# Conditional RMS-norm gated GELU feed-forward with ternary, token-quantised down projection

A Trainium2 kernel in raw Bass, and a series of changes to it. Each change is traced through the code, then its result is given.

The kernel walks 16 tiles of 512 tokens: on the compute engines tiles 0 and 1 are peeled, a `Fori` of 3 turns covers 4 tiles each, and the last two tiles are peeled again. Sync moves tiles through four `x_sb` slots, Scalar and Pool normalise, PE transposes and multiplies, and Vector scales, combines value and gate, and quantises. Up weights and activations are split into fp16 high and low parts with power-of-two scales that `comp` undoes, while down weights are clamped to ternary values in `dw_q`. Each engine runs its own instruction list, on the compute engines software-pipelined so that a step also prepares the next tile and finishes earlier ones. Only semaphores order the engines, and most of those used per tile count one kind of event over all tiles.

## The reference

~~~python
import numpy as np
import jax
import jax.numpy as jnp
def _softmax(x, axis=-1):
    return jax.nn.softmax(x, axis=axis)
def _gelu(x):
    return jax.nn.gelu(x, approximate=True)
def _silu(x):
    return jax.nn.silu(x)
def _sigmoid(x):
    return jax.nn.sigmoid(x)
def _layernorm(x, axis=-1, eps=1e-05):
    m = jnp.mean(x, axis=axis, keepdims=True)
    v = jnp.var(x, axis=axis, keepdims=True)
    return (x - m) / jnp.sqrt(v + eps)
def _scatter_add(tgt, idx, src, axis=0):
    return tgt.at[idx].add(src)
def _segment_sum(src, seg, n):
    return jax.ops.segment_sum(src, seg, n)
kernel_name = 'mk_cond_seq_d1_seqx_r4_0b3fc7'
def setup_inputs(seed: int=0):
    np.random.seed(seed)
    _w = jnp.asarray
    def _rec_inputs():
        import jax
        import jax.numpy as jnp
        _rk = jax.random.key(seed)
        x = -0.0003929 + 0.9999 * jax.random.normal(jax.random.fold_in(_rk, 1), (128, 64, 256), jnp.float32)
        _lenS = 64 - jax.random.randint(jax.random.fold_in(_rk, 7), (128,), 0, max(1, 64 // 4) + 1, jnp.int32)
        _lenS2 = 64 - jax.random.randint(jax.random.fold_in(_rk, 8), (128,), 0, max(1, 64 // 4) + 1, jnp.int32)
        cond_256 = -0.0209273 + 1.04763 * jax.random.normal(jax.random.fold_in(_rk, 11), (128, 64), jnp.float32)
        return (x, cond_256)
    x, cond_256 = _rec_inputs()
    def _L0_cond_setup():
        import jax, jax.numpy as jnp
        import numpy as np
        EPS = 1e-06
        def act_quant(x):
            scale = 127.0 / jnp.clip(jnp.max(jnp.abs(x), axis=-1, keepdims=True), 1e-05, None)
            return jnp.clip(jnp.round(x * scale), -128.0, 127.0) / scale
        def weight_quant(w):
            scale = 1.0 / jnp.clip(jnp.mean(jnp.abs(w)), 1e-05, None)
            return jnp.clip(jnp.round(w * scale), -1.0, 1.0) / scale
        key = jax.random.key(seed)
        k0, k1, k2, k3, k4 = jax.random.split(key, 5)
        B, S, D, FF, C = (4, 1024, 256, 1024, 64)
        return {'x': jax.random.normal(k0, (B, S, D), jnp.float32), 'cond': jax.random.normal(k1, (B, C), jnp.float32), 'norm_w': jax.random.normal(k2, (D, C), jnp.float32) * 0.02, 'up_w': jax.random.normal(k3, (2 * FF, D), jnp.float32) * 0.02, 'down_w': jax.random.normal(k4, (D, FF), jnp.float32) * 0.02}
    _L0_cond_all = _L0_cond_setup()
    _L0_cond_in = {k: v for k, v in _L0_cond_all.items() if k in ('norm_w', 'up_w', 'down_w')}
    del _L0_cond_all
    return {'x': x, 'cond_256': cond_256, 'L0_cond_norm_w': _L0_cond_in['norm_w'], 'L0_cond_up_w': _L0_cond_in['up_w'], 'L0_cond_down_w': _L0_cond_in['down_w']}
def reference(x, cond_256, L0_cond_norm_w, L0_cond_up_w, L0_cond_down_w):
    import jax
    import jax.numpy as jnp
    def _L0_cond_ref(x, cond, norm_w, up_w, down_w):
        import jax, jax.numpy as jnp
        import numpy as np
        EPS = 1e-06
        def act_quant(x):
            scale = 127.0 / jnp.clip(jnp.max(jnp.abs(x), axis=-1, keepdims=True), 1e-05, None)
            return jnp.clip(jnp.round(x * scale), -128.0, 127.0) / scale
        def weight_quant(w):
            scale = 1.0 / jnp.clip(jnp.mean(jnp.abs(w)), 1e-05, None)
            return jnp.clip(jnp.round(w * scale), -1.0, 1.0) / scale
        scale = cond @ norm_w.T + 1.0
        ms = jnp.mean(x * x, axis=-1, keepdims=True)
        h = x * (scale[:, None, :] * jax.lax.rsqrt(ms + EPS))
        u = h @ up_w.T
        val, gate = jnp.split(u, 2, axis=-1)
        h = val * jax.nn.gelu(gate, approximate=False)
        hq = h + jax.lax.stop_gradient(act_quant(h) - h)
        wq = down_w + jax.lax.stop_gradient(weight_quant(down_w) - down_w)
        y = hq @ wq.T
        return y + x
    x = _L0_cond_ref(x, cond_256, L0_cond_norm_w, L0_cond_up_w, L0_cond_down_w)
    return x
_drawn_inputs = setup_inputs
def setup_inputs(seed=0):
    import zlib
    import numpy as np
    out = dict(_drawn_inputs(seed))
    spreads = {}
    factors = {'cond_256': 8.0, 'L0_cond_norm_w': 8.0}
    for name, (base, spread) in spreads.items():
        noise = np.random.default_rng([zlib.crc32(name.encode()), seed]).standard_normal(out[name].shape)
        drawn = base * np.exp(spread * noise) if base else spread * noise
        out[name] = jnp.asarray(drawn.astype(out[name].dtype))
    for name, factor in factors.items():
        out[name] = (out[name] * factor).astype(out[name].dtype)
    return out
~~~

## The kernel

This version passes the check below.

~~~python
import concourse.bass as bass
from concourse import mybir
from contextlib import ExitStack
UNROLL = 4
class Tile:
    def __init__(self, place, turn=0):
        self.place, self.turn = place, turn
        self.t = UNROLL * turn + place
        self.par = place % 2
        self.slot = place % UNROLL
        self.loads = turn + place // UNROLL + 1
    def before(self, n):
        return Tile(self.place - n, self.turn)
    def after(self, n):
        return Tile(self.place + n, self.turn)
    def has_before(self, n):
        return not isinstance(self.turn, int) or self.t >= n
def cond_bitlinear_ffn(nc: bass.Bass, x, condT, norm_wT, up_w, down_wT, out):
    fp32, fp16, bf16 = mybir.dt.float32, mybir.dt.float16, mybir.dt.bfloat16
    int16, int32 = mybir.dt.int16, mybir.dt.int32
    ALU, ACT, AX = mybir.AluOpType, mybir.ActivationFunctionType, mybir.AxisListType
    P = 128
    B, S, D = x.shape
    C = condT.shape[0]
    FF = up_w.shape[0] // 2
    KD = D // P
    NF = FF // P
    TOK = 512
    NG = TOK // P
    NT = B * S // TOK
    BT = TOK // S
    SP_B = P // BT
    VAL, GATE = 0, 1
    HALF = NG // 2
    PAIRS = NF // 2
    PARTS = [(0, 2), (2, 4), (4, 6), (6, 8)]
    EPS = 1e-6
    QMIN = 1e-5
    TINY = 1e-30
    W_TOP, H_TOP = 2.0 ** 14, 2.0 ** 10
    EXP_BITS = 0x7F800000
    x_tiles = x.rearrange("b s d -> (b s) d").rearrange("(t p n) d -> t p (n d)", p=P, n=NG)
    out_tiles = out.rearrange("b s d -> (b s) d").rearrange("(t p n) d -> t p (n d)", p=P, n=NG)
    ctx = ExitStack()
    with ctx:
        def sb(name, shape, dt):
            return ctx.enter_context(nc.sbuf_tensor(name, shape, dt))
        def pb(name, shape, dt=fp32):
            return ctx.enter_context(nc.psum_tensor(name, shape, dt))
        def sem(name):
            return ctx.enter_context(nc.semaphore(name))
        ident = sb("ident", [P, P], fp32)
        ones = sb("ones", [P, P], fp32)
        half_neg = sb("half_neg", [P, NG], fp32)
        eps = sb("eps", [P, NG], fp32)
        cond_sb = sb("cond_sb", [C, B], fp32)
        norm_sb = sb("norm_sb", [C, D], fp32)
        scaleT = sb("scaleT", [P, KD, B], fp32)
        smax = sb("smax", [P, 1], fp32)
        stop = sb("stop", [1, 4], fp32)
        spow = sb("spow", [P, 1], fp32)
        srec = sb("srec", [P, 1], fp32)
        w_nat = sb("w_nat", [P, NF, 2, D], fp32)
        wmax = sb("wmax", [P, NF, 2], fp32)
        wpow = sb("wpow", [P, NF, 2], fp32)
        wrec = sb("wrec", [P, NF, 2], fp32)
        comp = sb("comp", [P, NF, 2], fp32)
        w_hi = sb("w_hi", [P, NF, 2, KD, P], fp16)
        w_lo = sb("w_lo", [P, NF, 2, KD, P], fp16)
        table = sb("table", [P, 1], fp32)
        dw = sb("dw", [P, NF, D], fp32)
        dw_abs = sb("dw_abs", [P, NF, D], bf16)
        dw_int = sb("dw_int", [P, NF, D], int16)
        dw_q = sb("dw_q", [P, NF, D], bf16)
        dsum = sb("dsum", [P, 1], fp32)
        dmean = sb("dmean", [P, 1], fp32)
        drec = sb("drec", [P, 1], fp32)
        dmean127 = sb("dmean127", [P, 1], fp32)
        x_sb = sb("x_sb", [P, UNROLL, NG * D], fp32)
        squares_out = sb("squares_out", [P, NG, D], fp32)
        msq = sb("msq", [P, NG], fp32)
        msq_eps = sb("msq_eps", [P, NG], fp32)
        rms = sb("rms", [P, NG], fp32)
        xr = sb("xr", [P, NG, D], fp32)
        hT = sb("hT", [P, KD, TOK], fp32)
        h_hi = sb("h_hi", [P, 2, KD, TOK], fp16)
        h_lo = sb("h_lo", [P, 2, KD, TOK], fp16)
        gel = sb("gel", [P, 2, TOK], fp32)
        act_h = sb("act_h", [P, 2, NF, TOK], fp32)
        amax = sb("amax", [P, 2, TOK], fp32)
        amax_part = sb("amax_part", [P, len(PARTS), TOK], fp32)
        tmax = sb("tmax", [P, NG], fp32)
        tclip = sb("tclip", [P, NG], fp32)
        trec = sb("trec", [P, NG], fp32)
        qscale = sb("qscale", [P, NG], fp32)
        deq = sb("deq", [P, 2, NG], fp32)
        q_int = sb("q_int", [P, NF, TOK], int16)
        q_bf = sb("q_bf", [P, NF, TOK], bf16)
        y_sc = sb("y_sc", [P, 2, HALF * D], fp32)
        y_out = sb("y_out", [P, 2, NG * D], fp32)
        ps_gate = [pb(f"ps_gate{i}", [P, TOK]) for i in range(2)]
        ps_val = [pb(f"ps_val{i}", [P, TOK]) for i in range(2)]
        ps_xT = pb("ps_xT", [P, TOK])
        ps_mT = pb("ps_mT", [P, TOK])
        ps_sc = pb("ps_sc", [P, TOK])
        ps_y = pb("ps_y", [P, HALF * D])
        cond_loaded = sem("cond_loaded")
        w_loaded = [sem(f"w_loaded{c}") for c in range(NF)]
        dw_loaded = sem("dw_loaded")
        x_loaded = [sem(f"x_loaded{i}") for i in range(UNROLL)]
        y_stored = [sem(f"y_stored{i}") for i in range(2)]
        const_ready = sem("const_ready")
        rms_step = sem("rms_step")
        rms_ready = sem("rms_ready")
        hi_ready = sem("hi_ready")
        lo_ready = sem("lo_ready")
        y_summed = sem("y_summed")
        setup_step = sem("setup_step")
        wrec_ready = sem("wrec_ready")
        wsplit_ready = sem("wsplit_ready")
        smax_ready = sem("smax_ready")
        spow_ready = sem("spow_ready")
        comp_ready = sem("comp_ready")
        dsum_ready = sem("dsum_ready")
        dw_ready = sem("dw_ready")
        hT_ready = sem("hT_ready")
        h_ready = sem("h_ready")
        amax_ready = sem("amax_ready")
        part_ready = sem("part_ready")
        tmax_ready = sem("tmax_ready")
        tscale_step = sem("tscale_step")
        qscale_ready = sem("qscale_ready")
        qint_ready = sem("qint_ready")
        drec_ready = sem("drec_ready")
        y_last_summed = sem("y_last_summed")
        table_ready = sem("table_ready")
        dwint_ready = sem("dwint_ready")
        wscaled_ready = sem("wscaled_ready")
        whi_ready = sem("whi_ready")
        msq_ready = sem("msq_ready")
        xr_ready = sem("xr_ready")
        gelu_ready = sem("gelu_ready")
        q_ready = sem("q_ready")
        y_scaled = sem("y_scaled")
        wT_ready = sem("wT_ready")
        scale_ready = sem("scale_ready")
        smaxT_ready = sem("smaxT_ready")
        spowB_ready = sem("spowB_ready")
        dtotal_ready = sem("dtotal_ready")
        xT_ready = sem("xT_ready")
        gate_ready = sem("gate_ready")
        val_ready = sem("val_ready")
        amaxT_ready = sem("amaxT_ready")
        qscaleB_ready = sem("qscaleB_ready")
        y_ready = sem("y_ready")
        y_last_ready = sem("y_last_ready")
        W_BANKS = [ps_mT, ps_sc, ps_y]
        X0_BANKS = [ps_xT, ps_gate[1]]
        LAST_BANKS = ps_gate + ps_val
        W_AHEAD = 2
        W_GROUPS = [(0, 1), (1, 2), (2, 4), (4, 6), (6, 8)]
        GROUPS_FIRST = 3
        def group_of(c):
            return [g for g, (lo, hi) in enumerate(W_GROUPS) if lo <= c < hi][0]
        TURNS = (NT - 4) // UNROLL
        assert (NT - 4) % UNROLL == 0 and TURNS >= 1
        block = ctx.enter_context(nc.Block())
        @block.sync
        def _(sp):
            sp.dma_start(cond_sb[:, :], condT).then_inc(cond_loaded, 16)
            sp.dma_start(norm_sb[:, :], norm_wT).then_inc(cond_loaded, 16)
            sp.dma_start(x_sb[:, 0, :], x_tiles[0, :, :]).then_inc(x_loaded[0], 16)
            w_chunks = up_w.rearrange("(s c p) d -> c p s d", s=2, p=P)
            for c in range(NF):
                sp.dma_start(w_nat[:, c, :, :], w_chunks[c, :, :, :]).then_inc(w_loaded[c], 16)
            sp.dma_start(x_sb[:, 1, :], x_tiles[1, :, :]).then_inc(x_loaded[1], 16)
            sp.dma_start(dw[:, :, :], down_wT.rearrange("(f p) d -> p f d", p=P)).then_inc(dw_loaded, 16)
            for t in range(2, UNROLL):
                sp.dma_start(x_sb[:, t, :], x_tiles[t, :, :]).then_inc(x_loaded[t], 16)
            def store_and_load(tile, load=True):
                sp.wait_ge(y_summed, 2 * tile.t + 2)
                sp.dma_start(out_tiles[bass.ds(tile.t, 1), :, :].rearrange("t p m -> p t m"),
                             y_out[:, tile.par:tile.par + 1, :]).then_inc(y_stored[tile.par], 16)
                if load:
                    sp.dma_start(x_sb[:, tile.slot:tile.slot + 1, :],
                                 x_tiles[bass.ds(tile.t + UNROLL, 1), :, :].rearrange("t p m -> p t m"))\
                        .then_inc(x_loaded[tile.slot], 16)
            with sp.Fori(0, NT // UNROLL - 1) as turn:
                for place in range(UNROLL):
                    store_and_load(Tile(place, turn))
            for t in range(NT - UNROLL, NT - 1):
                store_and_load(Tile(t), load=False)
            last = Tile(NT - 1)
            for half in range(2):
                cols = slice(half * HALF * D, (half + 1) * HALF * D)
                sp.wait_ge(y_last_summed, (half + 1) * HALF)
                sp.dma_start(out_tiles[last.t, :, cols], y_out[:, last.par, cols]).then_inc(y_stored[last.par], 16)
            sp.wait_ge(y_stored[0], 16 * (NT // 2))
            sp.wait_ge(y_stored[1], 16 * (NT // 2 + 1))
        @block.gpsimd
        def _(pool):
            nc.gpsimd.memset(ones[:, :], 1.0).then_inc(const_ready, 1)
            nc.gpsimd.memset(half_neg[:, :], -0.5).then_inc(const_ready, 1)
            nc.gpsimd.memset(eps[:, :], EPS).then_inc(const_ready, 1)
            nc.gpsimd.memset(ident[:, :], 0.0).then_inc(const_ready, 1)
            pool.wait_ge(const_ready, 4)
            nc.gpsimd.affine_select(out=ident[:, :], in_=ident[:, :], compare_op=ALU.not_equal, fill=1.0,
                                    base=0, pattern=[[-1, P]], channel_multiplier=1).then_inc(const_ready, 1)
            def rms_prep(tile):
                pool.wait_ge(msq_ready, tile.t + 1)
                nc.gpsimd.tensor_tensor(msq_eps[:, :], msq[:, :], eps[:, :], ALU.add).then_inc(rms_step, 1)
                pool.wait_ge(rms_step, tile.t + 1)
                nc.gpsimd.tensor_tensor(rms[:, :], msq_eps[:, :], half_neg[:, :], ALU.pow).then_inc(rms_ready, 1)
            def w_scale(c):
                pool.wait_ge(wrec_ready, group_of(c) + 1)
                nc.gpsimd.tensor_tensor(w_nat[:, c, :, :], w_nat[:, c, :, :],
                                        wrec[:, c, :].unsqueeze(2).broadcast_to([P, 2, D]), ALU.mult)\
                    .then_inc(wscaled_ready, 1)
            def low_part(tile, k):
                if k == 0 and tile.has_before(2):
                    pool.wait_ge(val_ready, NF * (tile.t - 1))
                pool.wait_ge(hi_ready, KD * tile.t + k + 1)
                nc.gpsimd.tensor_tensor(h_lo[:, tile.par, k, :], hT[:, k, :], h_hi[:, tile.par, k, :],
                                        ALU.subtract).then_inc(lo_ready, 1)
            def sum_y(tile, half):
                if half == 0 and tile.has_before(2):
                    pool.wait_ge(y_stored[tile.par], 8 * (tile.t - tile.par))
                pool.wait_ge(y_scaled, 2 * tile.t + half + 1)
                cols = slice(half * HALF * D, (half + 1) * HALF * D)
                nc.gpsimd.tensor_tensor(y_out[:, tile.par, cols], y_sc[:, half, :], x_sb[:, tile.slot, cols],
                                        ALU.add).then_inc(y_summed, 1)
            def step(tile, post=True, prep=True, old=True):
                if prep:
                    rms_prep(tile.after(1))
                if old:
                    sum_y(tile.before(2), 1)
                if prep:
                    for k in range(KD):
                        low_part(tile.after(1), k)
                if post:
                    sum_y(tile.before(1), 0)
            rms_prep(Tile(0))
            w_scale(0)
            w_scale(1)
            for k in range(KD):
                low_part(Tile(0), k)
            w_scale(2)
            w_scale(3)
            rms_prep(Tile(1))
            for c in range(4, NF):
                w_scale(c)
            for k in range(KD):
                low_part(Tile(1), k)
            step(Tile(1), old=False)
            with pool.Fori(0, TURNS) as turn:
                for j in range(UNROLL):
                    step(Tile(2 + j, turn))
            step(Tile(NT - 2))
            step(Tile(NT - 1), prep=False)
            sum_y(Tile(NT - 2), 1)
        @block.scalar
        def _(act):
            def squares(tile):
                if tile.has_before(1):
                    act.wait_ge(rms_ready, tile.t)
                act.wait_ge(x_loaded[tile.slot], 16 * tile.loads)
                for n in range(NG):
                    ins = nc.scalar.activation(squares_out[:, n, :], x_sb[:, tile.slot, n * D:(n + 1) * D], ACT.Square,
                                               scale=D ** -0.5, accum_out=msq[:, n:n + 1])
                ins.then_inc(msq_ready, 1)
            def scale_x(tile):
                if tile.has_before(1):
                    act.wait_ge(xT_ready, KD * tile.t)
                act.wait_ge(rms_ready, tile.t + 1)
                for n in range(NG):
                    ins = nc.scalar.activation(xr[:, n, :], x_sb[:, tile.slot, n * D:(n + 1) * D],
                                               ACT.Copy, scale=rms[:, n:n + 1])
                ins.then_inc(xr_ready, 1)
            def high_part(tile, k):
                if k == 0 and tile.has_before(2):
                    act.wait_ge(val_ready, NF * (tile.t - 1))
                    act.wait_ge(lo_ready, KD * (tile.t - 1))
                act.wait_ge(hT_ready, KD * tile.t + k + 1)
                nc.scalar.copy(h_hi[:, tile.par, k, :], hT[:, k, :]).then_inc(hi_ready, 1)
            def w_high(c):
                act.wait_ge(wT_ready, c + 1)
                nc.scalar.copy(w_hi[:, c, :, :, :].rearrange("p s k f -> p (s k f)"), W_BANKS[c % 3][:, :])\
                    .then_inc(whi_ready, 1)
            def gelu(tile, c):
                n = NF * tile.t + c
                if tile.has_before(1) or c >= 2:
                    act.wait_ge(h_ready, n - 1)
                if not tile.has_before(1):
                    act.wait_ge(comp_ready, group_of(c) + 1)
                act.wait_ge(gate_ready, n + 1)
                nc.scalar.activation(gel[:, c % 2, :], ps_gate[c % 2][:, :], ACT.Gelu,
                                     scale=comp[:, c, GATE:GATE + 1]).then_inc(gelu_ready, 1)
            def cast_q(tile, j):
                if tile.has_before(1):
                    act.wait_ge(y_ready, 2 * tile.t)
                act.wait_ge(qint_ready, PAIRS * tile.t + j + 1)
                nc.scalar.copy(q_bf[:, 2 * j:2 * j + 2, :], q_int[:, 2 * j:2 * j + 2, :]).then_inc(q_ready, 1)
            def scale_y(tile, half):
                if tile.has_before(1):
                    act.wait_ge(y_summed, 2 * tile.t + half - 1)
                act.wait_ge(y_ready, 2 * tile.t + half + 1)
                for g in range(HALF):
                    n = half * HALF + g
                    ins = nc.scalar.activation(y_sc[:, half, g * D:(g + 1) * D], ps_y[:, g * D:(g + 1) * D],
                                               ACT.Copy, scale=deq[:, tile.par, n:n + 1])
                ins.then_inc(y_scaled, 1)
            def step(tile, up=True, post=True, prep=True, old=True, first=False, second=False):
                for c in range(NF):
                    if c == 0 and old:
                        scale_y(tile.before(2), 1)
                    if c == NF - 1 and post:
                        scale_y(tile.before(1), 0)
                    if up:
                        gelu(tile, c)
                    if c == 0 and prep:
                        squares(tile.after(1))
                    if c == 1 and prep:
                        scale_x(tile.after(1))
                    if post:
                        for j in {2: [0], 3: [1, 2], 5: [3]}.get(c, []):
                            cast_q(tile.before(1), j)
                    if first and c + W_AHEAD < NF:
                        w_high(c + W_AHEAD)
                    if first and c == NF - 2:
                        act.wait_ge(dw_loaded, 16)
                        nc.scalar.activation(dw_abs[:, :, :], dw[:, :, :], ACT.Abs, accum_out=dsum[:, :])\
                            .then_inc(dsum_ready, 1)
                    if second and c == 0:
                        act.wait_ge(drec_ready, 1)
                        nc.scalar.activation(dw_int[:, :, :], dw[:, :, :], ACT.Copy, scale=drec[:, 0:1])\
                            .then_inc(dwint_ready, 1)
                    if c in (4, 6) and prep:
                        high_part(tile.after(1), (c - 4) // 2)
            act.wait_ge(const_ready, 2)
            nc.scalar.activation(table[:, :], half_neg[:, 0:1], ACT.Gelu).then_inc(table_ready, 1)
            squares(Tile(0))
            scale_x(Tile(0))
            w_high(0)
            for k in range(KD):
                high_part(Tile(0), k)
            w_high(1)
            step(Tile(0), post=False, old=False, first=True)
            step(Tile(1), old=False, second=True)
            with act.Fori(0, TURNS) as turn:
                for j in range(UNROLL):
                    step(Tile(2 + j, turn))
            step(Tile(NT - 2))
            step(Tile(NT - 1), prep=False)
            scale_y(Tile(NT - 2), 1)
            for j in range(PAIRS):
                cast_q(Tile(NT - 1), j)
        @block.vector
        def _(dve):
            count = [0]
            def chain(ins):
                count[0] += 1
                ins.then_inc(setup_step, 1)
                dve.wait_ge(setup_step, count[0])
            def scale_power(dst, src, top):
                chain(nc.vector.tensor_scalar(dst, src, TINY, 1.0 / top, ALU.max, ALU.mult))
                chain(nc.vector.tensor_scalar(dst.bitcast(int32), dst.bitcast(int32), EXP_BITS, None,
                                              ALU.bitwise_and))
            def w_scales(g):
                lo, hi = W_GROUPS[g]
                for c in range(lo, hi):
                    dve.wait_ge(w_loaded[c], 16)
                    ins = nc.vector.tensor_reduce(wmax[:, c, :], w_nat[:, c, :, :], AX.X, ALU.max,
                                                  apply_absolute_value=True)
                chain(ins)
                scale_power(wpow[:, lo:hi, :], wmax[:, lo:hi, :], W_TOP)
                nc.vector.reciprocal(wrec[:, lo:hi, :], wpow[:, lo:hi, :]).then_inc(wrec_ready, 1)
            def compensation(g):
                lo, hi = W_GROUPS[g]
                nc.vector.tensor_scalar(comp[:, lo:hi, :], wpow[:, lo:hi, :], spow[:, 0:1], None, ALU.mult)\
                    .then_inc(comp_ready, 1)
            def w_low(c):
                dve.wait_ge(whi_ready, c + 1)
                nc.vector.tensor_tensor(w_lo[:, c, :, :, :].rearrange("p s k f -> p (s k f)"), W_BANKS[c % 3][:, :],
                                        w_hi[:, c, :, :, :].rearrange("p s k f -> p (s k f)"), ALU.subtract)\
                    .then_inc(wsplit_ready, 1)
            def cond_scale():
                dve.wait_ge(scale_ready, 1)
                chain(nc.vector.tensor_scalar(scaleT[:, :, :], ps_xT[:, 0:KD * B].rearrange("p (k b) -> p k b", k=KD),
                                              1.0, None, ALU.add))
                nc.vector.tensor_reduce(smax[:, :], scaleT[:, :, :], AX.XY, ALU.max,
                                        apply_absolute_value=True).then_inc(smax_ready, 1)
            def cond_power():
                dve.wait_ge(smaxT_ready, 1)
                chain(nc.vector.tensor_reduce(stop[:, 0:1], ps_val[0][0:1, 0:P], AX.X, ALU.max))
                chain(nc.vector.tensor_scalar(stop[:, 1:2], stop[:, 0:1], TINY, 1.0 / H_TOP, ALU.max, ALU.mult))
                nc.vector.tensor_scalar(stop[:, 2:3].bitcast(int32), stop[:, 1:2].bitcast(int32), EXP_BITS, None,
                                        ALU.bitwise_and).then_inc(spow_ready, 1)
            def cond_apply():
                dve.wait_ge(spowB_ready, 1)
                chain(nc.vector.tensor_copy(spow[:, :], ps_val[1][:, 0:1]))
                chain(nc.vector.reciprocal(srec[:, :], spow[:, :]))
                chain(nc.vector.tensor_scalar(scaleT[:, :, :], scaleT[:, :, :], srec[:, 0:1], None, ALU.mult))
            def down_weight_mean():
                dve.wait_ge(dtotal_ready, 1)
                chain(nc.vector.tensor_scalar(dmean[:, :], ps_sc[:, 0:1], 1.0 / (D * FF), QMIN, ALU.mult, ALU.max))
                nc.vector.reciprocal(drec[:, :], dmean[:, :]).then_inc(drec_ready, 1)
                chain(nc.vector.tensor_scalar(dmean127[:, :], dmean[:, :], 1.0 / 127.0, None, ALU.mult))
            def ternary_down_weights():
                dve.wait_ge(dwint_ready, 1)
                nc.vector.tensor_scalar(dw_q[:, :, :], dw_int[:, :, :], 1.0, -1.0, ALU.min, ALU.max)\
                    .then_inc(dw_ready, 1)
            def scale_hT(tile, k):
                if tile.has_before(1):
                    dve.wait_ge(lo_ready, KD * (tile.t - 1) + k + 1)
                dve.wait_ge(xT_ready, KD * tile.t + k + 1)
                bank = X0_BANKS[k] if not tile.has_before(1) else ps_xT
                s = scaleT[:, k, bass.ds(BT * tile.t, BT)]
                s = s.unsqueeze(1).unsqueeze(3).broadcast_to([P, NG, BT, SP_B])
                nc.vector.tensor_tensor(hT[:, k, :].rearrange("p (n b s) -> p n b s", n=NG, b=BT),
                                        bank[:, :].rearrange("p (n b s) -> p n b s", n=NG, b=BT),
                                        s, ALU.mult).then_inc(hT_ready, 1)
            def combine(tile, c):
                n = NF * tile.t + c
                if not tile.has_before(1):
                    dve.wait_ge(comp_ready, group_of(c) + 1)
                dve.wait_ge(gelu_ready, n + 1)
                dve.wait_ge(val_ready, n + 1)
                nc.vector.scalar_tensor_tensor(act_h[:, tile.par, c, :], ps_val[c % 2][:, :], comp[:, c, VAL:VAL + 1],
                                               gel[:, c % 2, :], ALU.mult, ALU.mult).then_inc(h_ready, 1)
            def part_max(tile, i):
                lo, hi = PARTS[i]
                dve.wait_ge(h_ready, NF * tile.t + hi)
                nc.vector.tensor_reduce(amax_part[:, i, :], act_h[:, tile.par, lo:hi, :].rearrange("p c t -> p t c"),
                                        AX.X, ALU.max, apply_absolute_value=True).then_inc(part_ready, 1)
                if i > 0:
                    so_far = amax_part[:, 0, :] if i == 1 else amax[:, tile.par, :]
                    if i > 1:
                        dve.wait_ge(amax_ready, (len(PARTS) - 1) * tile.t + i - 1)
                    dve.wait_ge(part_ready, len(PARTS) * tile.t + i + 1)
                    nc.vector.tensor_tensor(amax[:, tile.par, :], so_far, amax_part[:, i, :], ALU.max)\
                        .then_inc(amax_ready, 1)
            def token_scales(tile):
                dve.wait_ge(amaxT_ready, tile.t + 1)
                nc.vector.tensor_reduce(tmax[:, :], ps_mT[:, :].rearrange("p (n f) -> p n f", n=NG), AX.X,
                                        ALU.max).then_inc(tmax_ready, 1)
                dve.wait_ge(tmax_ready, tile.t + 1)
                nc.vector.tensor_scalar(tclip[:, :], tmax[:, :], QMIN, None, ALU.max).then_inc(tscale_step, 1)
                dve.wait_ge(tscale_step, 2 * tile.t + 1)
                nc.vector.reciprocal(trec[:, :], tclip[:, :]).then_inc(tscale_step, 1)
                nc.vector.tensor_scalar(deq[:, tile.par, :], tclip[:, :], dmean127[:, 0:1], None, ALU.mult)
                dve.wait_ge(tscale_step, 2 * tile.t + 2)
                nc.vector.tensor_scalar(qscale[:, :], trec[:, :], 127.0, None, ALU.mult).then_inc(qscale_ready, 1)
            def quantise(tile, j):
                if tile.has_before(1):
                    dve.wait_ge(q_ready, PAIRS * (tile.t - 1) + j + 1)
                dve.wait_ge(qscaleB_ready, tile.t + 1)
                nc.vector.tensor_tensor(q_int[:, 2 * j:2 * j + 2, :], act_h[:, tile.par, 2 * j:2 * j + 2, :],
                                        ps_sc[:, :].unsqueeze(1).broadcast_to([P, 2, TOK]), ALU.mult)\
                    .then_inc(qint_ready, 1)
            def step(tile, up=True, post=True, prep=True, first=False, second=False):
                for c in range(NF):
                    if up:
                        combine(tile, c)
                    if first and c + W_AHEAD < NF:
                        w_low(c + W_AHEAD)
                    if first and c + GROUPS_FIRST < len(W_GROUPS):
                        w_scales(c + GROUPS_FIRST)
                        compensation(c + GROUPS_FIRST)
                    if c == 0 and post:
                        token_scales(tile.before(1))
                    if post:
                        for j in {1: [0], 2: [1, 2], 4: [3]}.get(c, []):
                            quantise(tile.before(1), j)
                    if second and c == 4:
                        ternary_down_weights()
                    if c in (3, 5) and prep:
                        scale_hT(tile.after(1), (c - 3) // 2)
                    if c % 2 == 1 and up:
                        part_max(tile, c // 2)
            cond_scale()
            w_scales(0)
            cond_power()
            w_scales(1)
            cond_apply()
            w_low(0)
            for k in range(KD):
                scale_hT(Tile(0), k)
            compensation(0)
            compensation(1)
            w_scales(2)
            compensation(2)
            w_low(1)
            step(Tile(0), post=False, first=True)
            down_weight_mean()
            step(Tile(1), second=True)
            with dve.Fori(0, TURNS) as turn:
                for j in range(UNROLL):
                    step(Tile(2 + j, turn))
            step(Tile(NT - 2))
            step(Tile(NT - 1), prep=False)
            last = Tile(NT - 1)
            token_scales(last)
            for j in range(PAIRS):
                quantise(last, j)
            dve.wait_ge(y_stored[last.par], 8 * (last.t - last.par))
            for n in range(NG):
                dve.wait_ge(y_last_ready, n + 1)
                cols = slice(n * D, (n + 1) * D)
                nc.vector.scalar_tensor_tensor(y_out[:, last.par, cols], LAST_BANKS[n][:, 0:D],
                                               deq[:, last.par, n:n + 1], x_sb[:, last.slot, cols],
                                               ALU.mult, ALU.add).then_inc(y_last_summed, 1)
        @block.tensor
        def _(pe):
            def transpose_x(tile, k):
                if k == 0:
                    pe.wait_ge(xr_ready, tile.t + 1)
                if tile.has_before(1):
                    pe.wait_ge(hT_ready, KD * tile.t + k)
                bank = ps_xT if tile.has_before(1) else X0_BANKS[k]
                for n in range(NG):
                    ins = nc.tensor.transpose(bank[:, n * P:(n + 1) * P], xr[:, n, k * P:(k + 1) * P], ident[:, :])
                ins.then_inc(xT_ready, 1)
            def transpose_w(c):
                pe.wait_ge(wscaled_ready, c + 1)
                if c >= 3:
                    pe.wait_ge(wsplit_ready, c - 2)
                for s in (VAL, GATE):
                    for k in range(KD):
                        col = (s * KD + k) * P
                        ins = nc.tensor.transpose(W_BANKS[c % 3][:, col:col + P], w_nat[:, c, s, k * P:(k + 1) * P],
                                                  ident[:, :])
                ins.then_inc(wT_ready, 1)
            def project(bank, tile, c, s, first):
                for k in range(KD):
                    if first:
                        pe.wait_ge(hi_ready, KD * tile.t + k + 1)
                    nc.tensor.matmul(bank, w_hi[:, c, s, k, :], h_hi[:, tile.par, k, :], start=(k == 0), stop=False)
                    nc.tensor.matmul(bank, w_lo[:, c, s, k, :], h_hi[:, tile.par, k, :], start=False, stop=False)
                for k in range(KD):
                    if first:
                        pe.wait_ge(lo_ready, KD * tile.t + k + 1)
                    ins = nc.tensor.matmul(bank, w_hi[:, c, s, k, :], h_lo[:, tile.par, k, :], start=False,
                                           stop=(k == KD - 1))
                return ins
            def up_chunk(tile, c):
                n = NF * tile.t + c
                later = tile.has_before(1) or c >= 2
                if later:
                    pe.wait_ge(gelu_ready, n - 1)
                project(ps_gate[c % 2][:, :], tile, c, GATE, c == 0).then_inc(gate_ready, 1)
                if later:
                    pe.wait_ge(h_ready, n - 1)
                project(ps_val[c % 2][:, :], tile, c, VAL, False).then_inc(val_ready, 1)
            def transpose_amax(tile):
                pe.wait_ge(amax_ready, (len(PARTS) - 1) * (tile.t + 1))
                if tile.has_before(1):
                    pe.wait_ge(tmax_ready, tile.t)
                for n in range(NG):
                    ins = nc.tensor.transpose(ps_mT[:, n * P:(n + 1) * P], amax[:, tile.par, n * P:(n + 1) * P],
                                              ident[:, :])
                ins.then_inc(amaxT_ready, 1)
            def spread_qscale(tile):
                pe.wait_ge(qscale_ready, tile.t + 1)
                if tile.has_before(1):
                    pe.wait_ge(qint_ready, PAIRS * tile.t)
                for n in range(NG):
                    ins = nc.tensor.transpose(ps_sc[:, n * P:(n + 1) * P], qscale[:, n:n + 1].broadcast_to([P, P]),
                                              ident[:, :])
                ins.then_inc(qscaleB_ready, 1)
            def down(tile, half):
                if half == 0 and not tile.has_before(1):
                    pe.wait_ge(dw_ready, 1)
                if half == 0:
                    pe.wait_ge(q_ready, PAIRS * (tile.t + 1))
                if half == 1 or tile.has_before(1):
                    pe.wait_ge(y_scaled, 2 * tile.t + half)
                for g in range(HALF):
                    n = half * HALF + g
                    for f in range(NF):
                        ins = nc.tensor.matmul(ps_y[:, g * D:(g + 1) * D], q_bf[:, f, n * P:(n + 1) * P],
                                               dw_q[:, f, :], start=(f == 0), stop=(f == NF - 1))
                ins.then_inc(y_ready, 1)
            def step(tile, up=True, post=True, prep=True, first=False):
                for c in range(NF):
                    if first:
                        pe.wait_ge(wsplit_ready, c + 1)
                    if up:
                        up_chunk(tile, c)
                    if first and c + W_AHEAD < NF:
                        transpose_w(c + W_AHEAD)
                    if c == 0 and post:
                        transpose_amax(tile.before(1))
                    if c == 1 and post:
                        spread_qscale(tile.before(1))
                    if c == 2 and prep:
                        transpose_x(tile.after(1), 0)
                    if c == 4 and prep:
                        transpose_x(tile.after(1), 1)
                    if c >= NF - 2 and post:
                        down(tile.before(1), c - (NF - 2))
            pe.wait_ge(const_ready, 5)
            pe.wait_ge(cond_loaded, 32)
            for k in range(KD):
                ins = nc.tensor.matmul(ps_xT[:, k * B:(k + 1) * B], norm_sb[:, k * P:(k + 1) * P], cond_sb[:, :],
                                       start=True, stop=True)
            ins.then_inc(scale_ready, 1)
            pe.wait_ge(smax_ready, 1)
            nc.tensor.transpose(ps_val[0][0:1, 0:P], smax[:, :], ident[:, :]).then_inc(smaxT_ready, 1)
            pe.wait_ge(spow_ready, 1)
            nc.tensor.matmul(ps_val[1][:, 0:1], ones[0:1, :], stop[:, 2:3], start=True, stop=True)\
                .then_inc(spowB_ready, 1)
            transpose_w(0)
            for k in range(KD):
                transpose_x(Tile(0), k)
            transpose_w(1)
            step(Tile(0), post=False, first=True)
            pe.wait_ge(dsum_ready, 1)
            nc.tensor.matmul(ps_sc[:, 0:1], ones[:, :], dsum[:, :], start=True, stop=True).then_inc(dtotal_ready, 1)
            step(Tile(1))
            with pe.Fori(0, TURNS) as turn:
                for j in range(UNROLL):
                    step(Tile(2 + j, turn))
            step(Tile(NT - 2))
            step(Tile(NT - 1), prep=False)
            last = Tile(NT - 1)
            transpose_amax(last)
            spread_qscale(last)
            pe.wait_ge(gelu_ready, NF * NT)
            pe.wait_ge(h_ready, NF * NT)
            for j in range(PAIRS):
                pe.wait_ge(q_ready, PAIRS * last.t + j + 1)
                for n in range(NG):
                    for f in range(2 * j, 2 * j + 2):
                        ins = nc.tensor.matmul(LAST_BANKS[n][:, 0:D], q_bf[:, f, n * P:(n + 1) * P], dw_q[:, f, :],
                                               start=(f == 0), stop=(f == NF - 1))
                    if j == PAIRS - 1:
                        ins.then_inc(y_last_ready, 1)
def kernel(x, cond_256, L0_cond_norm_w, L0_cond_up_w, L0_cond_down_w):
    import numpy as _np
    import concourse.bacc as _bacc
    from concourse import mybir as _mybir
    from concourse.bass_utils import run_bass_kernel_spmd as _run
    nc = _bacc.Bacc("TRN2", target_bir_lowering=False, num_devices=1)
    laid_out = {
        "x": _np.ascontiguousarray(x),
        "condT": _np.ascontiguousarray(_np.asarray(cond_256).T),
        "norm_wT": _np.ascontiguousarray(_np.asarray(L0_cond_norm_w).T),
        "up_w": _np.ascontiguousarray(L0_cond_up_w),
        "down_wT": _np.ascontiguousarray(_np.asarray(L0_cond_down_w).T),
    }
    args = [nc.dram_tensor(name, a.shape, _mybir.dt.from_np(a.dtype), kind="ExternalInput").ap()
            for name, a in laid_out.items()]
    out = nc.dram_tensor("out", laid_out["x"].shape, _mybir.dt.float32, kind="ExternalOutput").ap()
    cond_bitlinear_ffn(nc, *args, out)
    r = _run(nc, [laid_out], core_ids=[0])
    return r.results[0]["out"]
~~~

## The check

Each version is built for the chip and then run in the instruction-level simulator with its race detector on. The run must end, and the outputs must be finite and agree with the reference within bounds. A version can fail by a data race (a PSUM bank conflict among them), a semaphore race, a deadlock, NaN or inf, wrong values, a read of memory that it has not written, or a refusal by the build. The simulator fills memory that was never written with NaN and refuses most reads of bytes that still belong to an earlier tile.

## Change 1, to the kernel above

~~~diff
--- before.py
+++ after.py
@@ -212,7 +212,8 @@
                 pool.wait_ge(rms_step, tile.t + 1)
                 nc.gpsimd.tensor_tensor(rms[:, :], msq_eps[:, :], half_neg[:, :], ALU.pow).then_inc(rms_ready, 1)
             def w_scale(c):
-                pool.wait_ge(wrec_ready, group_of(c) + 1)
+                group = [g for g, (lo, hi) in enumerate(W_GROUPS) if lo <= c < hi][0]
+                pool.wait_ge(wrec_ready, group + 1)
                 nc.gpsimd.tensor_tensor(w_nat[:, c, :, :], w_nat[:, c, :, :],
                                         wrec[:, c, :].unsqueeze(2).broadcast_to([P, 2, D]), ALU.mult)\
                     .then_inc(wscaled_ready, 1)
@@ -239,25 +240,28 @@
                         low_part(tile.after(1), k)
                 if post:
                     sum_y(tile.before(1), 0)
+            w_scale(0)
             rms_prep(Tile(0))
-            w_scale(0)
             w_scale(1)
+            w_scale(2)
             for k in range(KD):
                 low_part(Tile(0), k)
-            w_scale(2)
             w_scale(3)
             rms_prep(Tile(1))
             for c in range(4, NF):
                 w_scale(c)
             for k in range(KD):
                 low_part(Tile(1), k)
+            pool.wait_ge(dwint_ready, 1)
+            nc.gpsimd.tensor_scalar(dw_q[:, :, :], dw_int[:, :, :], 1.0, -1.0, ALU.min, ALU.max).then_inc(dw_ready, 1)
             step(Tile(1), old=False)
             with pool.Fori(0, TURNS) as turn:
                 for j in range(UNROLL):
                     step(Tile(2 + j, turn))
             step(Tile(NT - 2))
             step(Tile(NT - 1), prep=False)
-            sum_y(Tile(NT - 2), 1)
+            step(Tile(NT), prep=False)
+            step(Tile(NT + 1), prep=False, post=False)
         @block.scalar
         def _(act):
             def squares(tile):
@@ -290,8 +294,6 @@
                 n = NF * tile.t + c
                 if tile.has_before(1) or c >= 2:
                     act.wait_ge(h_ready, n - 1)
-                if not tile.has_before(1):
-                    act.wait_ge(comp_ready, group_of(c) + 1)
                 act.wait_ge(gate_ready, n + 1)
                 nc.scalar.activation(gel[:, c % 2, :], ps_gate[c % 2][:, :], ACT.Gelu,
                                      scale=comp[:, c, GATE:GATE + 1]).then_inc(gelu_ready, 1)
@@ -463,52 +465,39 @@
                         combine(tile, c)
                     if first and c + W_AHEAD < NF:
                         w_low(c + W_AHEAD)
-                    if first and c + GROUPS_FIRST < len(W_GROUPS):
-                        w_scales(c + GROUPS_FIRST)
-                        compensation(c + GROUPS_FIRST)
                     if c == 0 and post:
                         token_scales(tile.before(1))
                     if post:
                         for j in {1: [0], 2: [1, 2], 4: [3]}.get(c, []):
                             quantise(tile.before(1), j)
-                    if second and c == 4:
-                        ternary_down_weights()
                     if c in (3, 5) and prep:
                         scale_hT(tile.after(1), (c - 3) // 2)
                     if c % 2 == 1 and up:
                         part_max(tile, c // 2)
+            w_scales(0)
             cond_scale()
-            w_scales(0)
+            w_scales(1)
             cond_power()
-            w_scales(1)
+            w_scales(2)
             cond_apply()
             w_low(0)
             for k in range(KD):
                 scale_hT(Tile(0), k)
-            compensation(0)
-            compensation(1)
-            w_scales(2)
-            compensation(2)
             w_low(1)
+            for g in range(GROUPS_FIRST, len(W_GROUPS)):
+                w_scales(g)
+            for g in range(len(W_GROUPS)):
+                compensation(g)
+            dve.wait_ge(comp_ready, len(W_GROUPS))
             step(Tile(0), post=False, first=True)
             down_weight_mean()
-            step(Tile(1), second=True)
+            step(Tile(1))
             with dve.Fori(0, TURNS) as turn:
                 for j in range(UNROLL):
                     step(Tile(2 + j, turn))
             step(Tile(NT - 2))
             step(Tile(NT - 1), prep=False)
-            last = Tile(NT - 1)
-            token_scales(last)
-            for j in range(PAIRS):
-                quantise(last, j)
-            dve.wait_ge(y_stored[last.par], 8 * (last.t - last.par))
-            for n in range(NG):
-                dve.wait_ge(y_last_ready, n + 1)
-                cols = slice(n * D, (n + 1) * D)
-                nc.vector.scalar_tensor_tensor(y_out[:, last.par, cols], LAST_BANKS[n][:, 0:D],
-                                               deq[:, last.par, n:n + 1], x_sb[:, last.slot, cols],
-                                               ALU.mult, ALU.add).then_inc(y_last_summed, 1)
+            step(Tile(NT), up=False, prep=False)
         @block.tensor
         def _(pe):
             def transpose_x(tile, k):
~~~

This change moves the down-weight clamp to Pool, gathers every `w_scales` and `compensation` call before the first step, drops `gelu`'s wait on `comp_ready`, and replaces Vector's closing block and Pool's last `sum_y` with generic steps. Two things are to be checked: whether `y_scaled` and `y_last_summed` receive every increment that `sum_y` and the final stores wait for, and whether each first-tile `gelu` reads `comp` after `compensation` writes it.

Scalar calls `scale_y` once in its step for tile 1, twice in each step for tiles 2 to 15, and once in `scale_y(Tile(NT - 2), 1)`: 30 increments of `y_scaled`. Pool's `step(Tile(NT), prep=False)` reaches `sum_y` for tile 15, half 0, which waits for 2·15 + 0 + 1 = 31. The only line that raised `y_last_summed` is deleted, while Sync waits for 2. Both waits starve, but only at the last tile.

`gelu(Tile(0), 0)` now waits only for `gate_ready` at 1. PE's first `project` needs `wsplit_ready` 1, `hi_ready` 2 and `lo_ready` 2, which on Vector go back to `w_low(0)` and the two `scale_hT(Tile(0), k)` calls.

`compensation(0)` stands behind those, after `w_low(1)`, which itself waits for Scalar's last copy before `gelu`, and after `w_scales(3)` and `w_scales(4)` with four `w_loaded` waits and four reductions. `dve.wait_ge(comp_ready, len(W_GROUPS))` holds Vector alone. Scalar therefore reads `comp[:, c, GATE:GATE + 1]` unwritten, in tile 0, long before the starved waits are met.

Verdict: it reads memory that it has not written, or goes out of bounds.

Result: the version read memory that it had not written, or went out of bounds.

~~~text
RuntimeError: Attempt to read data for sbuf tensor comp (id: 21) accessed memory that's uninitialized
~~~

## Change 2, to the kernel above

~~~diff
--- before.py
+++ after.py
@@ -160,8 +160,6 @@
         W_AHEAD = 2
         W_GROUPS = [(0, 1), (1, 2), (2, 4), (4, 6), (6, 8)]
         GROUPS_FIRST = 3
-        def group_of(c):
-            return [g for g, (lo, hi) in enumerate(W_GROUPS) if lo <= c < hi][0]
         TURNS = (NT - 4) // UNROLL
         assert (NT - 4) % UNROLL == 0 and TURNS >= 1
         block = ctx.enter_context(nc.Block())
@@ -212,7 +210,8 @@
                 pool.wait_ge(rms_step, tile.t + 1)
                 nc.gpsimd.tensor_tensor(rms[:, :], msq_eps[:, :], half_neg[:, :], ALU.pow).then_inc(rms_ready, 1)
             def w_scale(c):
-                pool.wait_ge(wrec_ready, group_of(c) + 1)
+                group = [g for g, (lo, hi) in enumerate(W_GROUPS) if lo <= c < hi][0]
+                pool.wait_ge(wrec_ready, group + 1)
                 nc.gpsimd.tensor_tensor(w_nat[:, c, :, :], w_nat[:, c, :, :],
                                         wrec[:, c, :].unsqueeze(2).broadcast_to([P, 2, D]), ALU.mult)\
                     .then_inc(wscaled_ready, 1)
@@ -242,9 +241,9 @@
             rms_prep(Tile(0))
             w_scale(0)
             w_scale(1)
+            w_scale(2)
             for k in range(KD):
                 low_part(Tile(0), k)
-            w_scale(2)
             w_scale(3)
             rms_prep(Tile(1))
             for c in range(4, NF):
@@ -290,8 +289,6 @@
                 n = NF * tile.t + c
                 if tile.has_before(1) or c >= 2:
                     act.wait_ge(h_ready, n - 1)
-                if not tile.has_before(1):
-                    act.wait_ge(comp_ready, group_of(c) + 1)
                 act.wait_ge(gate_ready, n + 1)
                 nc.scalar.activation(gel[:, c % 2, :], ps_gate[c % 2][:, :], ACT.Gelu,
                                      scale=comp[:, c, GATE:GATE + 1]).then_inc(gelu_ready, 1)
@@ -344,6 +341,7 @@
             for k in range(KD):
                 high_part(Tile(0), k)
             w_high(1)
+            act.wait_ge(comp_ready, len(W_GROUPS))
             step(Tile(0), post=False, old=False, first=True)
             step(Tile(1), old=False, second=True)
             with act.Fori(0, TURNS) as turn:
@@ -421,8 +419,6 @@
                                         s, ALU.mult).then_inc(hT_ready, 1)
             def combine(tile, c):
                 n = NF * tile.t + c
-                if not tile.has_before(1):
-                    dve.wait_ge(comp_ready, group_of(c) + 1)
                 dve.wait_ge(gelu_ready, n + 1)
                 dve.wait_ge(val_ready, n + 1)
                 nc.vector.scalar_tensor_tensor(act_h[:, tile.par, c, :], ps_val[c % 2][:, :], comp[:, c, VAL:VAL + 1],
@@ -463,9 +459,6 @@
                         combine(tile, c)
                     if first and c + W_AHEAD < NF:
                         w_low(c + W_AHEAD)
-                    if first and c + GROUPS_FIRST < len(W_GROUPS):
-                        w_scales(c + GROUPS_FIRST)
-                        compensation(c + GROUPS_FIRST)
                     if c == 0 and post:
                         token_scales(tile.before(1))
                     if post:
@@ -485,11 +478,13 @@
             w_low(0)
             for k in range(KD):
                 scale_hT(Tile(0), k)
-            compensation(0)
-            compensation(1)
             w_scales(2)
-            compensation(2)
             w_low(1)
+            for g in range(GROUPS_FIRST, len(W_GROUPS)):
+                w_scales(g)
+            for g in range(len(W_GROUPS)):
+                compensation(g)
+            dve.wait_ge(comp_ready, len(W_GROUPS))
             step(Tile(0), post=False, first=True)
             down_weight_mean()
             step(Tile(1), second=True)
~~~

This change runs all `w_scales` and `compensation` calls before the first step, replaces the per-group `comp_ready` waits with one on each reading engine, and moves `w_scale(2)` ahead of `low_part(Tile(0), k)`. Two things are to be checked: whether `wrec_ready` can reach 3 without needing `lo_ready` from tile 0, and whether both `comp_ready` waits precede every read of `comp` by `gelu` and `combine`.

Pool's `w_scale(2)` has group index 2 and waits for `wrec_ready` at 3, and `low_part(Tile(0), k)`, which raises `lo_ready`, now stands behind it. Ahead of `w_scales(2)` Vector has `w_low(0)` and two `scale_hT(Tile(0), k)` calls. `w_low(0)` needs Pool's `rms_prep(Tile(0))` and `w_scale(0)`, PE's `transpose_w(0)` and Scalar's `w_high(0)`; both Pool calls precede `w_scale(2)`. `scale_hT` skips its `lo_ready` wait, since `tile.has_before(1)` is false for tile 0. The `cond_` calls wait for PE's opening matmuls and transpose, which need nothing from `low_part`. `w_scales(2)` adds two `w_loaded` waits and Vector's own `setup_step` chain, so `wrec_ready` reaches 3 without `lo_ready`.

Five `compensation` calls raise `comp_ready` to 5. `act.wait_ge(comp_ready, len(W_GROUPS))` precedes Scalar's first `gelu`, and the `dve` wait precedes the first `combine`. The Trainium skill's PSUM page states that ScalarE and VectorE queues are strict FIFO, so every read follows its wait.

Vector gets there: `w_low(1)` needs `whi_ready` at 2, from `w_high(1)`, which Scalar issues before its wait, and `w_scales(3)` and `w_scales(4)` need loads and Vector's own `setup_step` chain. Both places hold.

Verdict: it passes the check.

Result: the version passed the check.

## Change 3, on top of change 2

~~~diff
--- before.py
+++ after.py
@@ -256,7 +256,8 @@
                     step(Tile(2 + j, turn))
             step(Tile(NT - 2))
             step(Tile(NT - 1), prep=False)
-            sum_y(Tile(NT - 2), 1)
+            step(Tile(NT), prep=False)
+            step(Tile(NT + 1), prep=False, post=False)
         @block.scalar
         def _(act):
             def squares(tile):
@@ -336,11 +337,11 @@
             act.wait_ge(const_ready, 2)
             nc.scalar.activation(table[:, :], half_neg[:, 0:1], ACT.Gelu).then_inc(table_ready, 1)
             squares(Tile(0))
+            w_high(0)
             scale_x(Tile(0))
-            w_high(0)
+            w_high(1)
             for k in range(KD):
                 high_part(Tile(0), k)
-            w_high(1)
             act.wait_ge(comp_ready, len(W_GROUPS))
             step(Tile(0), post=False, old=False, first=True)
             step(Tile(1), old=False, second=True)
~~~

This change replaces Pool's closing `sum_y` with two further `step` calls and moves Scalar's `w_high(0)` and `w_high(1)` ahead of `scale_x(Tile(0))` and the `high_part` calls. Two things are to be checked: whether `wT_ready` reaches 1 without `xr_ready` and 2 without `hi_ready`, and whether every `y_scaled` count that the closing `sum_y` calls wait for is produced by a `scale_y`.

PE issues `transpose_w(0)`, the two `transpose_x(Tile(0), k)` calls, then `transpose_w(1)`. The first needs `wscaled_ready` at 1 and no `xr_ready`, so `w_high(0)` can precede `scale_x(Tile(0))`. The last follows transposes that need `xr_ready` at 1, which `scale_x` raises before `w_high(1)`, and `wscaled_ready` at 2, which Pool raises before any `low_part`. No `hi_ready` is involved. This place holds.

Scalar calls `scale_y` once in its step for tile 1, twice in each of the 14 steps for tiles 2 to 15, and once in `scale_y(Tile(NT - 2), 1)`: 1 + 28 + 1 = 30 increments of `y_scaled`. They cover both halves of tiles 0 to 14. Scalar then has only `cast_q(Tile(NT - 1), j)` left, because Vector's closing loop finishes tile 15 itself.

Pool's `step(Tile(NT), prep=False)` runs `sum_y` for tile 14, half 1, at 30, then for tile 15, half 0. There `y_stored[1]` needs 8·14 = 112, which seven stores give, but `y_scaled` needs 2·15 + 0 + 1 = 31. No instruction remains to add it, so Pool never ends.

Verdict: it deadlocks.

Result: the version deadlocked.

~~~text
DeadlockException: Deadlock detected!
simulate(): machine quiescent with 7 timeline(s) still parked — deadlock:
  The program has branches, so an instruction said to be still to come may never run.
  Core 0: PL is stuck at I-367 (TensorTensor, kernel.py:229): y_scaled (Sem148) is 30 and must be >= 31. Everything found on this core that adds to it has run; ACT I-1056 (Activation, kernel.py:307) is the last in program order.
  Core 0: DVE is stuck at I-3553 (EventSemaphore, just after kernel.py:505): barrier_Pool_Activation_PE_DVE_SP_release (Sem97) is 0 and must be >= 1. PL I-3558 (EventSemaphore) would add 4, but comes 5 instructions after I-367, where PL is stuck.
[cut]
~~~

## Change 4, to the kernel above

~~~diff
--- before.py
+++ after.py
@@ -212,7 +212,8 @@
                 pool.wait_ge(rms_step, tile.t + 1)
                 nc.gpsimd.tensor_tensor(rms[:, :], msq_eps[:, :], half_neg[:, :], ALU.pow).then_inc(rms_ready, 1)
             def w_scale(c):
-                pool.wait_ge(wrec_ready, group_of(c) + 1)
+                group = [g for g, (lo, hi) in enumerate(W_GROUPS) if lo <= c < hi][0]
+                pool.wait_ge(wrec_ready, group + 1)
                 nc.gpsimd.tensor_tensor(w_nat[:, c, :, :], w_nat[:, c, :, :],
                                         wrec[:, c, :].unsqueeze(2).broadcast_to([P, 2, D]), ALU.mult)\
                     .then_inc(wscaled_ready, 1)
@@ -239,12 +240,12 @@
                         low_part(tile.after(1), k)
                 if post:
                     sum_y(tile.before(1), 0)
+            w_scale(0)
             rms_prep(Tile(0))
-            w_scale(0)
             w_scale(1)
+            w_scale(2)
             for k in range(KD):
                 low_part(Tile(0), k)
-            w_scale(2)
             w_scale(3)
             rms_prep(Tile(1))
             for c in range(4, NF):
~~~

This change computes the group index inside `w_scale` and reorders Pool's opening so that `w_scale(0)` precedes `rms_prep(Tile(0))` and `w_scale(2)` precedes the `low_part(Tile(0), k)` calls. Two things are to be checked: whether `wrec_ready` reaches 3 on Vector without needing tile 0's `lo_ready`, and whether it reaches 1 without needing the `rms_ready` increment that Pool now issues later.

Pool's `w_scale(2)` lies in `W_GROUPS` entry 2, so it waits for `wrec_ready` at 3 while tile 0's `low_part` calls stand behind it. On Vector, `w_scales(2)` follows `cond_apply()`, `w_low(0)`, two `scale_hT(Tile(0), k)` calls and two `compensation` calls. `w_low(0)` needs `whi_ready` at 1, from Scalar's `w_high(0)` behind `scale_x(Tile(0))`; that takes `rms_ready` 1 and `wscaled_ready` 1, both raised by Pool before `w_scale(2)`. `scale_hT` needs `xT_ready`, and its `lo_ready` wait is skipped because `tile.has_before(1)` is false. `compensation` reads Vector's own `wpow` and `spow`, and the `cond_` calls wait for PE's opening matmuls and transpose, which need nothing from `low_part`. Count 3 arrives without `lo_ready`.

`w_scales(0)` follows only `cond_scale()`, which waits for `scale_ready`. PE raises that after `const_ready` 5 and `cond_loaded` 32, and Pool issues all five `const_ready` increments before `w_scale(0)`. No `rms_ready` enters, so `wrec_ready` reaches 1.

Pool then meets `rms_prep(Tile(0))`, whose `msq_ready` comes from `squares(Tile(0))`, waiting only for `x_loaded[0]` at 16. The `w_scale` calls still run in order 0 to 7, so `transpose_w(c)` waiting for `c + 1` still names its chunk.

Verdict: it passes the check.

Result: the version passed the check.
